# A change to a kernel

A Trainium2 kernel in raw Bass. Each change is traced through the code before it is run; then its result is given, and at the end why.

## The inputs

From the reference program:

~~~python
kernel_name = 'mk_conv_attn_hybrid_d2_conv_nhwc256_r4_432037'
~~~

The reference program's inputs, by name, type and shape:

~~~text
x: float32 [4, 16, 16, 64]
L0_conv_offset_w: float32 [3, 3, 64, 27]
L0_conv_offset_b: float32 [1, 1, 1, 27]
L0_conv_dcn_weight: float32 [64, 64, 3, 3]
L1_attn_w_qkv: float32 [768, 64]
L1_attn_w_out: float32 [64, 256]
L1_attn_b_out: float32 [64]
L1_attn_w1: float32 [256, 64]
L1_attn_wv: float32 [256, 64]
L1_attn_w2: float32 [64, 256]
L1_attn_ln1_g: float32 [64]
L1_attn_ln1_b: float32 [64]
L1_attn_ln2_g: float32 [64]
L1_attn_ln2_b: float32 [64]
L1_ffn_U_i: float32 [64, 64]
L1_ffn_V_i: float32 [64, 64]
L1_ffn_b_i: float32 [64]
L1_ffn_U_f: float32 [64, 64]
L1_ffn_V_f: float32 [64, 64]
L1_ffn_b_f: float32 [64]
L1_ffn_U_c: float32 [64, 64]
L1_ffn_V_c: float32 [64, 64]
L1_ffn_b_c: float32 [64]
L1_ffn_U_o: float32 [64, 64]
L1_ffn_V_o: float32 [64, 64]
L1_ffn_b_o: float32 [64]
~~~

## The kernel

This version passes the check below. Parts that the changes do not touch are left out, as marked.

~~~python
from contextlib import ExitStack
import numpy as np
import concourse.bass as bass
from concourse import mybir
F32 = mybir.dt.float32
BF16 = mybir.dt.bfloat16
ALU = mybir.AluOpType
ACT = mybir.ActivationFunctionType
AX = mybir.AxisListType
P = 128
B, SIDE, C = 4, 16, 64
N = SIDE * SIDE
TAPS = 9
OFFS = 3 * TAPS
HALVES = N // P
HEADS, HD = 8, 32
HG = HEADS * HD // P
HPG = HEADS // HG
DFF = 256
# ... lines 20 to 29 stand in the diff
CW_OB = CW_DW + TAPS * C
CW_END = CW_OB + 1
AW_QKV, AW_OUT, AW_W1, AW_WV = 0, 768, 768 + HG * C, 768 + HG * C + DFF
AW_W2 = AW_WV + DFF
AW_BO = AW_W2 + FT * C
AW_END = AW_BO + 1
LW_V, LW_U, LW_END = 0, 3 * C, 6 * C
VEC_BO, VEC_G1, VEC_B1, VEC_G2, VEC_B2 = range(5)
def hybrid_kernel(nc, x_fm2, x_fm, conv_w, attn_w, lstm_w, vecs, consts, out):
    ctx = ExitStack()
    with ctx:
        def sb(name, shape, dt=F32):
            return ctx.enter_context(nc.sbuf_tensor(name, shape, dt))
        def bank(name):
            return ctx.enter_context(nc.psum_tensor(name, [P, 512], F32))
        def sem(name):
            return ctx.enter_context(nc.semaphore(name))
        X2 = sb("X2", [P, 2, N])
        X = sb("X", [C, B, N])
        CW = sb("CW", [P, CW_END])
        AW = sb("AW", [P, AW_END])
        LW = sb("LW", [C + 1, LW_END])
        VEC = sb("VEC", [P, 5, C])
        K = sb("K", [P, K_END])
        ident = K[:, K_ID:K_ID + P]
        pair = K[:, K_PAIR:K_PAIR + P]
        head_mask = K[:, K_MASK:K_MASK + HPG]
        base = K[:, K_BASE:K_BASE + 36].rearrange("p (h k d) -> p h k d", h=2, d=2)
        grid = K[:, K_GRID:K_GRID + SIDE]
        OW = CW[:, CW_OW:CW_DW].rearrange("p (t o) -> p t o", t=TAPS)
# ... lines 60 to 69 left out
        OM = sb("OM", [2 * OFFS, 2, N])
        POS = sb("POS", [P, 2, B, TAPS, HALVES])
# ... lines 72 to 75 left out
        Z = sb("Z", [P, 2, B, TAPS, C])
# ... lines 77 to 81 left out
        Y = sb("Y", [P, NT, C])
        YB = sb("YB", [P, NT, C])
        TB = sb("TB", [P, NT, C])
        YF = sb("YF", [C, B, N])
        KF = sb("KF", [P, HG, B, N])
        V = sb("V", [P, B, HALVES, HEADS * HD])
        QB = sb("QB", [P, HG, B, HPG, TT])
        nmax = sb("nmax", [P, 2])
        rsum = sb("rsum", [P, 2])
        rinv = sb("rinv", [P, 2])
        E = sb("E", [P, 2, N])
        ET = sb("ET", [P, 2, HALVES, P])
        O = sb("O", [P, HG, B, TT])
        AY = sb("AY", [C, P])
        R1 = sb("R1", [P, C])
        R2 = sb("R2", [P, C])
        X1 = sb("X1", [P, C])
        GE = sb("GE", [P, FT, P])
        FF = sb("FF", [P, FT, P])
        st = sb("st", [P, 3, 6])
        mv = sb("mv", [P, 3, 2])
        rs = sb("rs", [P, 3, 1])
        half_neg = sb("half_neg", [P, NT])
        T1 = sb("T1", [P, NT, C])
        LN3 = sb("LN3", [P, C])
        XT = sb("XT", [C + 1, NT, B, TT])
        VW = sb("VW", [P, 3, C])
        UW = sb("UW", [C + 1, 3, C])
        H = sb("H", [P, STEPS, B])
        HF = sb("HF", [C, B, TT])
# ... lines 112 to 120 stand in the diff
        b_at = banks[1:4]
# ... lines 122 to 127 stand in the diff
        p_link = sem("p_link")
        gn_sent, gn_avg, gn_var, gn_rs, xn_done, xc_done = (sem(n) for n in (
            "gn_sent", "gn_avg", "gn_var", "gn_rs", "xn_done", "xc_done"))
        om_mm, om_sb, omt_done, mask_act, mask_done, dist, hat_abs, hat_act, hat_done = (sem(n) for n in (
            "om_mm", "om_sb", "omt_done", "mask_act", "mask_done", "dist", "hat_abs", "hat_act", "hat_done"))
        z_mm, z_sb, a_done, at_mm, at_sb, cv_mm, t0f_done = (sem(n) for n in (
            "z_mm", "z_sb", "a_done", "at_mm", "at_sb", "cv_mm", "t0f_done"))
        t0_mm, t0_sb, ln0_mv, ln0_rs, y_done, yt_mm, yf_done, kv_mm, kv_sb, yb_done = (sem(n) for n in (
            "t0_mm", "t0_sb", "ln0_mv", "ln0_rs", "y_done", "yt_mm", "yf_done", "kv_mm", "kv_sb", "yb_done"))
        q_mm, q_done, s_mm, s_max, e_done, e_inv, e_norm, et_mm, et_sb, pv_mm, o_done = (sem(n) for n in (
            "q_mm", "q_done", "s_mm", "s_max", "e_done", "e_inv", "e_norm", "et_mm", "et_sb", "pv_mm", "o_done"))
        y_mm, r_done, ay_done, h_mm, ge_done, ff_done, ff_mm, t_mv, t_rs, t1_done, ln3_done, xt_mm, xt_done = (
# ... lines 140 to 145 stand in the diff
        hf_done, out_mm, out_add, stored = (sem(n) for n in ("hf_done", "out_mm", "out_add", "stored"))
        block = ctx.enter_context(nc.Block())
# ... lines 148 to 165 stand in the diff
                n[0] += 1
                ins.then_inc(p_link, 1)
                pool.wait_ge(p_link, n[0])
            nc.gpsimd.memset(XN[:], 0.0).then_inc(zeroed, 1)
            nc.gpsimd.memset(half_neg[:], -0.5).then_inc(zeroed, 1)
            nc.gpsimd.memset(H[:], 0.0).then_inc(zeroed, 1)
            nc.gpsimd.memset(VW[:], 0.0).then_inc(zeroed, 1)
            nc.gpsimd.memset(XT[:], 1.0).then_inc(zeroed, 1)
# ... lines 174 to 180 stand in the diff
            nc.gpsimd.tensor_tensor(grs[:, :, 0], gvar[:, :, 0], half_neg[:, 0:2], ALU.pow).then_inc(gn_rs, 1)
            pool.wait_ge(ld_lw, 16)
            for g, s in ((0, 0.5), (1, 1.0), (2, 0.5)):
                nc.gpsimd.tensor_scalar(VW[0:C, g, :], LW[0:C, LW_V + C * g:LW_V + C * (g + 1)], 0.5 * s, None,
                                        ALU.mult).then_inc(lw_done, 1)
                nc.gpsimd.tensor_scalar(UW[:, g, :], LW[:, LW_U + C * g:LW_U + C * (g + 1)], s, None,
                                        ALU.mult).then_inc(lw_done, 1)
            pool.wait_ge(ln0_mv, NT)
            link(nc.gpsimd.tensor_scalar(rs0[:, :, 0], mv0[:, :, 1], LN_EPS, None, ALU.add))
            nc.gpsimd.tensor_tensor(rs0[:, :, 0], rs0[:, :, 0], half_neg[:], ALU.pow).then_inc(ln0_rs, 1)
            pool.wait_ge(ld_v, 16)
            pool.wait_ge(t0_sb, 1)
            nc.gpsimd.tensor_tensor(TB[:], T0[:], VEC[:, VEC_B2:VEC_B2 + 1, :].to_broadcast([P, NT, C]),
                                    ALU.add).then_inc(yb_done, 1)
# ... lines 195 to 212 stand in the diff
            pe.wait_ge(gn_sent, 2)
            nc.tensor.matmul(b_misc[:, 0:4], pair, gme[:].rearrange("p j s -> p (j s)"),
                             start=True, stop=True).then_inc(gn_avg, 1)
            pe.wait_ge(ld_cw, 16)
            pe.wait_ge(xn_done, 2)
            for t in range(TAPS):
                dy, dx = t // 3, t % 3
                mm = nc.tensor.matmul(b_om[0:2 * OFFS, :].rearrange("p (j y x) -> p j y x", j=2, y=SIDE), OW[:, t, :],
                                      XN[:, :, dy:dy + SIDE, dx:dx + SIDE], start=(t == 0), stop=(t == TAPS - 1))
            mm.then_inc(om_mm, 1)
            def z(i):
                b, pt = divmod(i, 2)
                r = slice(C * (b % 2), C * (b % 2) + C)
# ... lines 226 to 235 left out
            for i in range(4):
                j, h = divmod(i, 2)
                mm = nc.tensor.transpose(b_omt[:, 54 * i:54 * (i + 1)], OM[:, j, P * h:P * (h + 1)],
                                         ident[0:54, 0:54])
            mm.then_inc(omt_done, 1)
            for i in range(2, 2 * B):
                z(i)
            def turn(g):
# ... lines 244 to 249 left out
                for pt in range(2):
                    for h in range(HALVES):
                        q = 2 * pt + h
                        mm = nc.tensor.transpose(b_at[g % 3][:, P * q:P * (q + 1)],
                                                 A[:, g % 4, h, P * pt:P * (pt + 1)], ident)
                mm.then_inc(at_mm, 1)
            def gather(g):
# ... lines 257 to 260 left out
                for pt in range(2):
                    mm = nc.tensor.matmul(b_cv[b % 2][C * pt:C * (pt + 1), 0:N], Z[:, pt, b, k, :],
                                          AT[:, g % 4, pt, :, :], start=(k == 0), stop=(k == TAPS - 1))
                mm.then_inc(cv_mm, 1)
# ... lines 265 to 270 left out
            for n in range(NT):
                mm = nc.tensor.transpose(b_misc[:, C * n:C * (n + 1)], T0F[:, n, :, :].rearrange("p b t -> p (b t)"), ident[0:C, 0:C])
            mm.then_inc(t0_mm, 1)
            for i in range(2):
                for n in range(4 * i, 4 * i + 4):
                    pe.wait_ge(y_done, n + 1)
                    mm = nc.tensor.transpose(banks[1 + i][0:C, P * (n % 4):P * (n % 4 + 1)], Y[:, n, :], ident)
                mm.then_inc(yt_mm, 1)
            pe.wait_ge(ld_aw, 16)
            pe.wait_ge(yf_done, 2)
            for i in range(4):
                hg, m = divmod(i, 2)
                nc.tensor.matmul(banks[3 + i][:], AW[0:C, AW_QKV + 256 + P * hg:AW_QKV + 256 + P * (hg + 1)],
                                 YF[:, 2 * m:2 * m + 2, :], start=True, stop=True).then_inc(kv_mm, 1)
            for i in range(4):
                if i == 3:
                    pe.wait_ge(kv_sb, 1)
                bk = [banks[7], banks[1], banks[2], banks[3]][i]
                for h in range(HALVES):
                    mm = nc.tensor.matmul(bk[:, 256 * h:256 * (h + 1)], YF[:, i, P * h:P * (h + 1)],
# ... lines 291 to 388 stand in the diff
            act.dma_start(X[:], x_fm).then_inc(ld_x1, 16)
            act.dma_start(LW[:], lstm_w).then_inc(ld_lw, 16)
            act.wait_ge(gn_rs, 1)
            act.wait_ge(xn_done, 2)
            for j in range(2):
                nc.scalar.copy(XC[:, j, :].rearrange("p (y x) -> p y x", y=SIDE), XN[:, j, 1:SIDE + 1, 1:SIDE + 1]
                               ).then_inc(xc_done, 1)
            def z_out(i):
                b, pt = divmod(i, 2)
                for m in range(2):
                    act.wait_ge(z_mm, 2 * i + m + 1)
                    nc.scalar.copy(Z[:, pt, b, :, :].rearrange("p k f -> p (k f)")[:, 288 * m:288 * (m + 1)],
                                   b_z[2 * (i % 2) + m][:, 0:288]).then_inc(z_sb, 1)
            act.wait_ge(om_mm, 1)
            nc.scalar.activation(OM[:].rearrange("p j q -> p (j q)"), b_om[0:2 * OFFS, :], ACT.Identity, bias=OB
# ... lines 404 to 407 left out
            for i in range(4):
                j, h = divmod(i, 2)
                src = b_omt[:, 54 * i:54 * (i + 1)].rearrange("p (b o) -> p b o", b=2)[:, :, 18:27]
                nc.scalar.activation(MK[:, 2 * j:2 * j + 2, :, h], src, ACT.Tanh, scale=0.5).then_inc(mask_act, 1)
            for b in range(B):
# ... lines 413 to 416 left out
                nc.scalar.activation(v, v, ACT.Relu, bias=1.0, scale=-1.0).then_inc(hat_act, 1)
# ... lines 418 to 420 left out
            for g in range(len(GROUPS)):
# ... lines 422 to 424 left out
                nc.scalar.copy(AT[:, g % 4, :, :, :].rearrange("p a h q -> p (a h q)"), b_at[g % 3][:]
                               ).then_inc(at_sb, 1)
            act.wait_ge(t0_mm, 1)
            nc.scalar.copy(T0[:].rearrange("p n c -> p (n c)"), b_misc[:]).then_inc(t0_sb, 1)
            for i in range(2):
                act.wait_ge(yt_mm, i + 1)
                nc.scalar.copy(YF[:, :, P * i:P * (i + 1)].rearrange("p b (n t) -> p n b t", n=4),
                               banks[1 + i][0:C, :].rearrange("p (n b t) -> p n b t", n=4, b=B)).then_inc(yf_done, 1)
            for i in range(8):
                act.wait_ge(kv_mm, i + 1)
                if i < 4:
                    hg, m = divmod(i, 2)
                    nc.scalar.copy(KF[:, hg, 2 * m:2 * m + 2, :].rearrange("p b q -> p (b q)"), banks[3 + i][:]
                                   ).then_inc(kv_sb, 1)
# ... lines 439 to 472 stand in the diff
                n[0] += 1
                ins.then_inc(v_link, 1)
                dve.wait_ge(v_link, n[0])
            dve.wait_ge(ld_x, 16)
            for j in range(2):
                ins = nc.vector.bn_stats(gstat[:, j, :], X2[:, j, :])
            link(ins)
            for j in range(2):
                ins = nc.vector.bn_aggr(gmv[:, j, :], gstat[:, j, :])
            link(ins)
            nc.vector.tensor_copy(gme[:, :, 0:1], gmv[:, :, 0:1]).then_inc(gn_sent, 1)
            link(nc.vector.tensor_tensor(gsq[:], gmv[:, :, 0:1], gmv[:, :, 0:1], ALU.mult))
            nc.vector.tensor_tensor(gme[:, :, 1:2], gsq[:], gmv[:, :, 1:2], ALU.add).then_inc(gn_sent, 1)
            dve.wait_ge(gn_avg, 1)
            link(nc.vector.tensor_copy(gmv[:].rearrange("p j s -> p (j s)"), b_misc[:, 0:4]))
            link(nc.vector.tensor_tensor(gsq[:], gmv[:, :, 0:1], gmv[:, :, 0:1], ALU.mult))
            nc.vector.tensor_tensor(gvar[:], gmv[:, :, 1:2], gsq[:], ALU.subtract).then_inc(gn_var, 1)
            dve.wait_ge(zeroed, 1)
            dve.wait_ge(gn_rs, 1)
            for j in range(2):
                nc.vector.tensor_scalar(XN[:, j, 1:SIDE + 1, 1:SIDE + 1],
                                        X2[:, j, :].rearrange("p (y x) -> p y x", y=SIDE),
                                        gmv[:, j, 0:1], grs[:, j, :], ALU.subtract, ALU.mult).then_inc(xn_done, 1)
# ... lines 496 to 498 left out
            for i in range(4):
                j, h = divmod(i, 2)
                src = b_omt[:, 54 * i:54 * (i + 1)].rearrange("p (b o) -> p b o", b=2)[:, :, 0:18].rearrange(
                    "p b (k d) -> p b k d", d=2)
                for bb in range(2):
                    ins = nc.vector.tensor_tensor(POS[:, :, 2 * j + bb, :, h].rearrange("p d k -> p k d"),
# ... lines 505 to 509 left out
            for b in range(B):
                kh = TAPS * HALVES
                p_b = POS[:, :, b, :, :].rearrange("p d k h -> p d (k h)")
                nc.vector.tensor_tensor(HAT[:, :, b, :, :, :].rearrange("p d k h v -> p d (k h) v"),
                                        p_b[:, :, :, None].to_broadcast([P, 2, kh, SIDE]),
                                        grid[:, None, None, :].to_broadcast([P, 2, kh, SIDE]),
                                        ALU.subtract).then_inc(dist, 1)
# ... lines 517 to 521 left out
            def sampled(b):
# ... lines 523 to 525 left out
                low, high = (b_cv[b % 2][C * i:C * (i + 1), 0:N].rearrange("p (n t) -> p n t", t=TT) for i in range(2))
                nc.vector.tensor_tensor(T0F[:, :, b, :], low, X[:, b, :].rearrange("p (n t) -> p n t", t=TT), ALU.add
                                        ).then_inc(t0f_done, 1)
                dve.wait_ge(t0f_done, 2 * b + 1)
                nc.vector.tensor_tensor(T0F[:, :, b, :], high, T0F[:, :, b, :], ALU.add).then_inc(t0f_done, 1)
            for g, (b, k) in enumerate(GROUPS):
# ... lines 532 to 535 left out
                sh = [P, HALVES, SIDE, SIDE]
                nc.vector.tensor_tensor(A[:, g % 4, :, :].rearrange("p h (y x) -> p h y x", y=SIDE),
                                        HAT[:, 0, b, k, :, :, None].to_broadcast(sh),
                                        HAT[:, 1, b, k, :, None, :].to_broadcast(sh), ALU.mult).then_inc(a_done, 1)
# ... lines 540 to 543 left out
            for n in range(NT):
                ins = nc.vector.bn_stats(st0[:, n, :], T0[:, n, :])
            link(ins)
            for n in range(NT):
                nc.vector.bn_aggr(mv0[:, n, :], st0[:, n, :]).then_inc(ln0_mv, 1)
            dve.wait_ge(ln0_rs, 1)
            for n in range(NT):
# ... lines 551 to 643 stand in the diff
    k[p, K_ID + p] = 1.0
    k[:, K_PAIR:K_PAIR + P] = np.where(p[:, None] // 2 == p[None, :] // 2, 0.5, 0.0)
    k[:, K_MASK:K_MASK + HPG] = np.where(p[:, None] // HD == np.arange(HPG)[None, :], HD ** -0.5, 0.0)
    base = np.zeros((P, HALVES, TAPS, 2), np.float32)
    for h in range(HALVES):
# ... lines 649 to 654 left out
def packed(i):
    f = {n: np.asarray(a) for n, a in i.items()}
    x = f["x"].reshape(B // 2, 2, N, C)
    a = {}
    a["x_fm2"] = np.ascontiguousarray(x.transpose(1, 3, 0, 2).reshape(P, 2, N))
    a["x_fm"] = np.ascontiguousarray(f["x"].reshape(B, N, C).transpose(2, 0, 1))
# ... lines 661 to 663 left out
    for h in range(2):
        r = slice(C * h, C * (h + 1))
# ... lines 666 to 670 left out
    aw[0:C, AW_QKV:AW_OUT] = f["L1_attn_w_qkv"].T
# ... lines 672 to 696 left out
~~~

## The check

Each version is built for the chip and then run in the instruction-level simulator with its race detector on. The run must end, and the outputs must be finite and agree with the reference within bounds. A version can fail by a data race, a semaphore race, a deadlock, NaN or inf, wrong values, a read of memory that it has not written, or a refusal by the build. The simulator fills memory that was never written with NaN and refuses most reads of bytes that still belong to an earlier tile.

## Change 1, to the kernel above

~~~diff
--- before.py
+++ after.py
@@ -20,10 +20,12 @@
 FT = DFF // P
 TT = 32
 NT = N // TT
-STEPS = 32
+STEPS = TT
 CHUNK = 16
+LEAD = 38
+OUT_LAG = 2
 GN_EPS = LN_EPS = 1e-5
-FILL = 512
+STEP_COLS = 1800
 K_ID, K_PAIR, K_MASK, K_BASE, K_GRID = 0, 128, 256, 260, 296
 K_END = 312
 CW_OW, CW_DW = 0, TAPS * 2 * OFFS
@@ -112,9 +114,8 @@
         SA = sb("SA", [C, 2, B, 4])
         CS = sb("CS", [C, B, 4])
         TO = sb("TO", [C, B])
-        TC = sb("TC", [C, B])
         OUT = sb("OUT", [P, 2, C])
-        FB = sb("FB", [P, FILL], BF16)
+        FB = sb("FB", [P, 512], BF16)
         banks = [bank(f"bank{i}") for i in range(8)]
         b_misc, b_om, b_omt = banks[0], banks[1], banks[2]
         b_z = banks[3:7]
@@ -122,6 +123,8 @@
         b_cv = banks[4:6]
         b_ig, b_o, b_fill, b_s0, b_s1, b_et, b_pv, b_t = banks
         b_s = [b_s0, b_s1]
+        b_w = [b_pv, b_t]
+        TC = b_o[0:C, 256:256 + B]
         ld_x, ld_x1, ld_cw, ld_aw, ld_lw, ld_k, ld_v, zeroed = (sem(n) for n in (
             "ld_x", "ld_x1", "ld_cw", "ld_aw", "ld_lw", "ld_k", "ld_v", "zeroed"))
         v_link = sem("v_link")
@@ -140,6 +143,7 @@
             sem(n) for n in ("y_mm", "r_done", "ay_done", "h_mm", "ge_done", "ff_done", "ff_mm", "t_mv",
                              "t_rs", "t1_done", "ln3_done", "xt_mm", "xt_done"))
         t_link = sem("t_link")
+        st_done = sem("st_done")
         tp_link = sem("tp_link")
         lw_done, ig_mm, o_mm, gates, o_gate, u_done, cell, tanh_c, h_done = (sem(n) for n in (
             "lw_done", "ig_mm", "o_mm", "gates", "o_gate", "u_done", "cell", "tanh_c", "h_done"))
@@ -148,18 +152,28 @@
         GROUPS = [(b, k) for b in range(B) for k in range(TAPS)]
         UNITS = [(hg, b) for hg in range(HG) for b in range(B)]
         NU = len(UNITS)
-        VL, PL = 7, 5
+        LAST = NT * STEPS
+        def start(m):
+            return m * STEPS - LEAD
+        def at(g):
+            return [(m, g - start(m)) for m in range(NT) if -2 <= g - start(m) < LEAD]
+        def leaving(g):
+            m, o = divmod(g - OUT_LAG, STEPS)
+            return m - 1 if o == 0 and 1 <= m <= NT else None
+        EVERY = range(start(0) - 2, LAST + 8)
         @block.sync
         def _(sp):
             sp.dma_start(X2[:], x_fm2).then_inc(ld_x, 16)
             sp.dma_start(CW[:], conv_w).then_inc(ld_cw, 16)
             sp.dma_start(AW[:], attn_w).then_inc(ld_aw, 16)
             sp.dma_start(VEC[:], vecs.rearrange("(o v) c -> o v c", o=1).to_broadcast([P, 5, C])).then_inc(ld_v, 16)
-            with sp.Fori(0, NT) as n:
-                sp.wait_ge(out_add, n + 1)
+            for m in range(NT):
+                sp.wait_ge(out_add, m + 1)
+                if m >= 1:
+                    sp.wait_ge(stored, 16 * B * m)
                 for b in range(B):
-                    sp.dma_start(out[b, bass.ds(n * TT, TT), :], OUT[TT * b:TT * (b + 1), 0, :]).then_inc(stored, 16)
-                sp.wait_ge(stored, (n + 1) * (16 * B))
+                    sp.dma_start(out[b, m * TT:(m + 1) * TT, :], OUT[TT * b:TT * (b + 1), m % 2, :]).then_inc(stored, 16)
+            sp.wait_ge(stored, NT * 16 * B)
         @block.gpsimd
         def _(pool):
             def link(ins, n=[0]):
@@ -174,7 +188,8 @@
             nc.gpsimd.memset(SA[:], 1.0).then_inc(zeroed, 1)
             nc.gpsimd.memset(CS[:], 0.0).then_inc(zeroed, 1)
             nc.gpsimd.memset(FB[:], 0.0).then_inc(zeroed, 1)
-            pool.wait_ge(zeroed, 8)
+            nc.gpsimd.memset(QB[:], 0.0).then_inc(zeroed, 1)
+            pool.wait_ge(zeroed, 9)
             nc.gpsimd.memset(SA[:, :, :, 0], 0.0).then_inc(zeroed, 1)
             pool.wait_ge(gn_var, 1)
             link(nc.gpsimd.tensor_scalar(gvar[:], gvar[:], GN_EPS, None, ALU.add))
@@ -195,18 +210,23 @@
             pool.wait_ge(y_done, NT)
             nc.gpsimd.tensor_tensor(YB[:], Y[:], VEC[:, VEC_BO:VEC_BO + 1, :].to_broadcast([P, NT, C]),
                                     ALU.add).then_inc(yb_done, 1)
-            with pool.Fori(0, NT) as n:
-                for j in range(3):
-                    pool.wait_ge(t_mv, n * 3 + (j + 1))
-                    nc.gpsimd.tensor_scalar(rs[:, j, :], mv[:, j, 1:2], LN_EPS, None, ALU.add).then_inc(tp_link, 1)
-                    pool.wait_ge(tp_link, n * 3 + (j + 1))
-                    nc.gpsimd.tensor_tensor(rs[:, j, :], rs[:, j, :], half_neg[:, 0:1], ALU.pow).then_inc(t_rs, 1)
-            with pool.Fori(0, NT) as n:
-                pool.wait_ge(out_mm, n)
-                pool.wait_ge(h_done, n * STEPS + STEPS)
-                nc.gpsimd.tensor_copy(HF[:, :, 0:STEPS - 1], H[0:C, 1:STEPS, :].rearrange("p s b -> p b s")
-                                      ).then_inc(hf_done, 1)
-                nc.gpsimd.tensor_copy(HF[:, :, STEPS - 1], H[0:C, 0, :]).then_inc(hf_done, 1)
+            for g in EVERY:
+                for m, o in at(g):
+                    if o in (24, 29, 32):
+                        j = (24, 29, 32).index(o)
+                        i = 3 * m + j + 1
+                        pool.wait_ge(t_mv, i)
+                        nc.gpsimd.tensor_scalar(rs[:, j, :], mv[:, j, 1:2], LN_EPS, None, ALU.add).then_inc(tp_link, 1)
+                        pool.wait_ge(tp_link, i)
+                        nc.gpsimd.tensor_tensor(rs[:, j, :], rs[:, j, :], half_neg[:, 0:1], ALU.pow).then_inc(t_rs, 1)
+                if g > 0 and g % STEPS == 0 and g <= LAST:
+                    m = g // STEPS - 1
+                    if m >= 1:
+                        pool.wait_ge(out_mm, m)
+                    pool.wait_ge(h_done, g)
+                    nc.gpsimd.tensor_copy(HF[:, :, 0:STEPS - 1], H[0:C, 1:STEPS, :].rearrange("p s b -> p b s")
+                                          ).then_inc(hf_done, 1)
+                    nc.gpsimd.tensor_copy(HF[:, :, STEPS - 1], H[0:C, 0, :]).then_inc(hf_done, 1)
         @block.tensor
         def _(pe):
             pe.wait_ge(ld_k, 16)
@@ -291,98 +311,147 @@
                                           AW[0:C, AW_QKV + 512:AW_QKV + 768], start=True, stop=True)
                 mm.then_inc(kv_mm, 1)
             pe.wait_ge(kv_sb, 8)
-            with pe.Fori(0, NT) as n:
-                pe.wait_ge(xt_done, n)
+            def queries(m):
+                if m >= 1:
+                    pe.wait_ge(et_sb, NU * m)
                 for hg in range(HG):
-                    mm = nc.tensor.matmul(b_t[:, P * hg:P * (hg + 1)], AW[0:C, AW_QKV + P * hg:AW_QKV + P * (hg + 1)],
-                                          YF[:, :, bass.ds(n * TT, TT)], start=True, stop=True)
+                    mm = nc.tensor.matmul(b_et[:, P * hg:P * (hg + 1)], AW[0:C, AW_QKV + P * hg:AW_QKV + P * (hg + 1)],
+                                          YF[:, :, TT * m:TT * (m + 1)], start=True, stop=True)
                 mm.then_inc(q_mm, 1)
-                def scores(u):
-                    hg, b = UNITS[u]
-                    if u == 0:
-                        pe.wait_ge(q_done, n * HG + HG)
-                    if u >= 2:
-                        pe.wait_ge(e_done, n * NU + (u - 1))
-                    nc.tensor.matmul(b_s[u % 2][:, 0:N], QB[:, hg, b, :, :].rearrange("p h t -> p (h t)"), KF[:, hg, b, :],
-                                     start=True, stop=True).then_inc(s_mm, 1)
-                def turn_probs(u):
-                    pe.wait_ge(e_norm, n * NU + (u + 1))
-                    if u >= 1:
-                        pe.wait_ge(et_sb, n * NU + u)
-                    for h in range(HALVES):
-                        mm = nc.tensor.transpose(b_et[:, P * h:P * (h + 1)], E[:, u % 2, P * h:P * (h + 1)], ident)
-                    mm.then_inc(et_mm, 1)
-                def weigh(u):
-                    hg, b = UNITS[u]
-                    pe.wait_ge(et_sb, n * NU + (u + 1))
-                    if u == B:
-                        pe.wait_ge(o_done, n * NU + HPG)
-                    for h in range(HALVES):
-                        mm = nc.tensor.matmul(b_pv[:, P * b:P * (b + 1)], V[:, b, h, P * hg:P * (hg + 1)],
-                                              ET[:, u % 2, h, :], start=(h == 0), stop=(h == HALVES - 1),
-                                              skip_group_check=True)
-                    mm.then_inc(pv_mm, 1)
-                for u in range(NU + 2):
-                    if u < NU:
-                        scores(u)
-                    if 1 <= u <= NU:
-                        turn_probs(u - 1)
-                    if u >= 2:
-                        weigh(u - 2)
-                pe.wait_ge(o_done, n * NU + NU)
+                return 4 * HG * P
+            def scores(m, u):
+                hg, b = UNITS[u]
+                i = NU * m + u
+                if b == 0:
+                    pe.wait_ge(q_done, NU * m + HPG * (hg + 1))
+                if i >= 2:
+                    pe.wait_ge(e_done, i - 1)
+                nc.tensor.matmul(b_s[i % 2][:, 0:N], QB[:, hg, b, :, :].rearrange("p h t -> p (h t)"), KF[:, hg, b, :],
+                                 start=True, stop=True).then_inc(s_mm, 1)
+                return 4 * N
+            def turn_probs(m, u):
+                i = NU * m + u
+                if u == 0:
+                    pe.wait_ge(q_done, NU * (m + 1))
+                elif i >= 1:
+                    pe.wait_ge(et_sb, i)
+                pe.wait_ge(e_norm, i + 1)
+                for h in range(HALVES):
+                    mm = nc.tensor.transpose(b_et[:, P * h:P * (h + 1)], E[:, i % 2, P * h:P * (h + 1)], ident)
+                mm.then_inc(et_mm, 1)
+                return 4 * P
+            def weigh(m, u):
+                hg, b = UNITS[u]
+                i = NU * m + u
+                pe.wait_ge(et_sb, i + 1)
+                if u == 0 and m >= 1:
+                    pe.wait_ge(o_done, NU * (m - 1) + HPG)
+                if u == B and m >= 1:
+                    pe.wait_ge(xt_done, m)
+                if u == B and m >= 2:
+                    pe.wait_ge(out_add, m - 1)
+                for h in range(HALVES):
+                    mm = nc.tensor.matmul(b_w[hg][:, P * b:P * (b + 1)], V[:, b, h, P * hg:P * (hg + 1)],
+                                          ET[:, i % 2, h, :], start=(h == 0), stop=(h == HALVES - 1),
+                                          skip_group_check=True)
+                mm.then_inc(pv_mm, 1)
+                return 4 * HALVES * P
+            def project(m):
+                pe.wait_ge(o_done, NU * (m + 1))
                 for hg in range(HG):
-                    nc.tensor.matmul(b_t[:, 0:C], O[:, hg, :, :].rearrange("p b t -> p (b t)"), AW[:, AW_OUT + C * hg:AW_OUT + C * (hg + 1)],
-                                     start=(hg == 0), stop=(hg == HG - 1))
+                    nc.tensor.matmul(b_t[:, 0:C], O[:, hg, :, :].rearrange("p b t -> p (b t)"),
+                                     AW[:, AW_OUT + C * hg:AW_OUT + C * (hg + 1)], start=(hg == 0), stop=(hg == HG - 1))
                 for hg in range(HG):
                     mm = nc.tensor.matmul(b_t[0:C, P:2 * P], AW[:, AW_OUT + C * hg:AW_OUT + C * (hg + 1)],
                                           O[:, hg, :, :], start=(hg == 0), stop=(hg == HG - 1))
                 mm.then_inc(y_mm, 1)
-                pe.wait_ge(ay_done, n + 1)
-                pe.wait_ge(r_done, n * 2 + 1)
-                for m in range(2 * FT):
-                    mm = nc.tensor.matmul(b_t[:, P * m:P * (m + 1)], AW[0:C, AW_W1 + P * m:AW_W1 + P * (m + 1)],
+                return 4 * HG * 2 * P
+            def widen(m):
+                pe.wait_ge(ay_done, m + 1)
+                pe.wait_ge(r_done, 2 * m + 1)
+                for j in range(2 * FT):
+                    mm = nc.tensor.matmul(b_t[:, P * j:P * (j + 1)], AW[0:C, AW_W1 + P * j:AW_W1 + P * (j + 1)],
                                           AY[:], start=True, stop=True)
                 mm.then_inc(h_mm, 1)
-                pe.wait_ge(ff_done, n + 1)
-                for m in range(FT):
-                    mm = nc.tensor.matmul(b_t[:, 0:C], FF[:, m, :], AW[:, AW_W2 + C * m:AW_W2 + C * (m + 1)],
-                                          start=(m == 0), stop=(m == FT - 1))
+                return 4 * 2 * FT * P
+            def narrow(m):
+                pe.wait_ge(ff_done, m + 1)
+                for j in range(FT):
+                    mm = nc.tensor.matmul(b_t[:, 0:C], FF[:, j, :], AW[:, AW_W2 + C * j:AW_W2 + C * (j + 1)],
+                                          start=(j == 0), stop=(j == FT - 1))
                 mm.then_inc(ff_mm, 1)
-                pe.wait_ge(ln3_done, n + 1)
+                return 4 * FT * P
+            def turn_input(m):
+                pe.wait_ge(ln3_done, m + 1)
                 nc.tensor.transpose(b_t[0:C, 0:P], LN3[:], ident).then_inc(xt_mm, 1)
-            pe.wait_ge(lw_done, 6)
-            pe.wait_ge(xt_done, NT)
-            pe.wait_ge(zeroed, 9)
-            def preload(n, c, g, dst, width, off, start):
+                return 2 * P
+            def turn_states(m):
+                pe.wait_ge(hf_done, 2 * (m + 1))
+                pe.wait_ge(xt_done, min(m + 2, NT))
+                nc.tensor.transpose(b_t[:, 0:C], HF[:].rearrange("p b s -> p (b s)"), ident[0:C, 0:C]).then_inc(out_mm, 1)
+                return 2 * P
+            def beside(g):
+                cols = 0
+                for m, o in at(g):
+                    if o == -2:
+                        cols += queries(m)
+                    if o in range(0, 2 * NU, 2):
+                        cols += scores(m, o // 2)
+                    if o in range(3, 3 + 2 * NU, 2):
+                        cols += turn_probs(m, (o - 3) // 2)
+                    if o in range(5, 5 + 2 * NU, 2):
+                        cols += weigh(m, (o - 5) // 2)
+                    if o == 22:
+                        cols += project(m)
+                    if o == 24:
+                        cols += widen(m)
+                    if o == 27:
+                        cols += narrow(m)
+                    if o == 34:
+                        cols += turn_input(m)
+                if leaving(g) is not None:
+                    cols += turn_states(leaving(g))
+                return cols
+            def preload(s, gate, dst, width, off, first):
+                m, c = divmod(s // CHUNK, STEPS // CHUNK)
                 o = dst[0:C, 0:CHUNK * width].rearrange("p (s q) -> p s q", q=width)[:, :, off:off + B]
-                r = XT[:, n, :, CHUNK * c:CHUNK * (c + 1)].rearrange("p b s -> p s b")
-                return nc.tensor.matmul(o, UW[:, g, :], r, start=start, stop=True, skip_group_check=True)
-            def fill(k):
-                for _ in range(k):
-                    nc.tensor.matmul(b_fill[:, 0:FILL], FB[:, 0:P], FB[:], start=True, stop=True)
-            fill(10)
-            with pe.Fori(0, NT) as n:
-                for s in range(STEPS):
-                    t = n * STEPS + s
-                    c, sc = divmod(s, CHUNK)
+                r = XT[:, m, :, CHUNK * c:CHUNK * (c + 1)].rearrange("p b s -> p s b")
+                nc.tensor.matmul(o, UW[:, gate, :], r, start=first, stop=True, skip_group_check=True)
+            def preload_ig(s):
+                if s >= 1:
+                    pe.wait_ge(gates, s)
+                pe.wait_ge(xt_done, s // STEPS + 1)
+                preload(s, 0, b_ig, 2 * B, 0, True)
+                preload(s, 1, b_ig, 2 * B, B, False)
+            def fill(cols):
+                while cols >= 128:
+                    n = min(cols, 512)
+                    nc.tensor.matmul(b_fill[:, 0:n], FB[:, 0:P], FB[:, 0:n], start=True, stop=True)
+                    cols -= n
+            for g in EVERY:
+                if g == 0:
+                    pe.wait_ge(lw_done, 6)
+                    pe.wait_ge(zeroed, 10)
+                    preload_ig(0)
+                if 0 <= g < LAST:
+                    sc = g % CHUNK
+                    if g >= 1:
+                        pe.wait_ge(h_done, g)
+                    for gate in range(2):
+                        mm = nc.tensor.matmul(b_ig[0:C, 8 * sc + 4 * gate:8 * sc + 4 * gate + 4], VW[:, gate, :],
+                                              H[:, g % STEPS, :], start=False, stop=True, skip_group_check=True)
+                    mm.then_inc(ig_mm, 1)
                     if sc == 0:
-                        pe.wait_ge(gates, t)
-                        preload(n, c, 0, b_ig, 2 * B, 0, True)
-                        preload(n, c, 1, b_ig, 2 * B, B, False)
-                        pe.wait_ge(o_gate, t)
-                        preload(n, c, 2, b_o, B, 0, True)
-                    pe.wait_ge(h_done, t)
-                    for g in range(2):
-                        mm = nc.tensor.matmul(b_ig[0:C, 8 * sc + 4 * g:8 * sc + 4 * g + 4], VW[:, g, :], H[:, s, :],
-                                              start=False, stop=True, skip_group_check=True)
-                    mm.then_inc(ig_mm, 1)
-                    nc.tensor.matmul(b_o[0:C, 4 * sc:4 * sc + 4], VW[:, 2, :], H[:, s, :], start=False, stop=True,
-                                     skip_group_check=True).then_inc(o_mm, 1)
-                    if sc < CHUNK - 1:
-                        fill(3)
-                pe.wait_ge(hf_done, n * 2 + 2)
-                pe.wait_ge(out_add, n)
-                nc.tensor.transpose(b_t[:, 0:C], HF[:].rearrange("p b s -> p (b s)"), ident[0:C, 0:C]).then_inc(out_mm, 1)
+                        preload(g, 2, b_o, B, 0, True)
+                    nc.tensor.matmul(b_o[0:C, 4 * sc:4 * sc + 4], VW[:, 2, :], H[:, g % STEPS, :], start=False,
+                                     stop=True, skip_group_check=True).then_inc(o_mm, 1)
+                cols = beside(g)
+                if 0 <= g < LAST:
+                    if (g + 1) % CHUNK == 0 and g + 1 < LAST:
+                        fill(STEP_COLS // 3 - cols)
+                        preload_ig(g + 1)
+                    else:
+                        fill(STEP_COLS - cols)
         @block.scalar
         def _(act):
             act.dma_start(K[:], consts).then_inc(ld_k, 16)
@@ -439,34 +508,50 @@
                 else:
                     bk = [banks[7], banks[1], banks[2], banks[3]][i - 4]
                     nc.scalar.copy(V[:, i - 4, :, :].rearrange("p h d -> p (h d)"), bk[:]).then_inc(kv_sb, 1)
-            with act.Fori(0, NT) as n:
-                def turned_out(u):
-                    act.wait_ge(et_mm, n * NU + (u + 1))
-                    if u >= 2:
-                        act.wait_ge(pv_mm, n * NU + (u - 1))
-                    nc.scalar.copy(ET[:, u % 2, :, :].rearrange("p h q -> p (h q)"), b_et[:, 0:N]).then_inc(et_sb, 1)
-                for u in range(NU):
-                    act.wait_ge(s_max, n * NU + (u + 1))
-                    if u >= 2:
-                        act.wait_ge(et_mm, n * NU + (u - 1))
-                    nc.scalar.activation(E[:, u % 2, :], b_s[u % 2][:, 0:N], ACT.Exp, bias=nmax[:, u % 2:u % 2 + 1],
-                                         accum_out=rsum[:, u % 2:u % 2 + 1]).then_inc(e_done, 1)
-                    if u >= 1:
-                        turned_out(u - 1)
-                turned_out(NU - 1)
-                act.wait_ge(h_mm, n + 1)
-                nc.scalar.activation(GE[:].rearrange("p m q -> p (m q)"), b_t[:, 0:FT * P], ACT.Gelu).then_inc(ge_done, 1)
-            with act.Fori(0, NT) as n:
-                for s in range(STEPS):
-                    t = n * STEPS + s
-                    sc = s % CHUNK
-                    act.wait_ge(ig_mm, t + 1)
+            def blocks(m, hg):
+                act.wait_ge(q_mm, m + 1)
+                if m >= 1:
+                    act.wait_ge(s_mm, NU * m)
+                for h in range(HPG):
+                    r = slice(HD * h, HD * (h + 1))
+                    nc.scalar.mul(QB[r, hg, :, h, :], b_et[r, P * hg:P * (hg + 1)].rearrange("p (b t) -> p b t", b=B),
+                                  HD ** -0.5).then_inc(q_done, 1)
+            def exponents(m, u):
+                i = NU * m + u
+                act.wait_ge(s_max, i + 1)
+                if i >= 2:
+                    act.wait_ge(et_mm, i - 1)
+                nc.scalar.activation(E[:, i % 2, :], b_s[i % 2][:, 0:N], ACT.Exp, bias=nmax[:, i % 2:i % 2 + 1],
+                                     accum_out=rsum[:, i % 2:i % 2 + 1]).then_inc(e_done, 1)
+            def turned(m, u):
+                i = NU * m + u
+                act.wait_ge(et_mm, i + 1)
+                if i >= 2:
+                    act.wait_ge(pv_mm, i - 1)
+                nc.scalar.copy(ET[:, i % 2, :, :].rearrange("p h q -> p (h q)"), b_et[:, 0:N]).then_inc(et_sb, 1)
+            def gelu(m):
+                act.wait_ge(h_mm, m + 1)
+                nc.scalar.activation(GE[:].rearrange("p j q -> p (j q)"), b_t[:, 0:FT * P], ACT.Gelu).then_inc(ge_done, 1)
+            act.wait_ge(zeroed, 10)
+            for g in EVERY:
+                if 0 <= g < LAST:
+                    sc = g % CHUNK
+                    act.wait_ge(ig_mm, g + 1)
                     nc.scalar.activation(SA[:, :, :, 2], b_ig[0:C, 8 * sc:8 * sc + 8].rearrange("p (g b) -> p g b", g=2),
                                          ACT.Tanh).then_inc(gates, 1)
-                    act.wait_ge(o_mm, t + 1)
+                    act.wait_ge(o_mm, g + 1)
                     nc.scalar.activation(TO[:], b_o[0:C, 4 * sc:4 * sc + 4], ACT.Tanh).then_inc(o_gate, 1)
-                    act.wait_ge(cell, t + 1)
-                    nc.scalar.activation(TC[:], CS[:, :, 3], ACT.Tanh, scale=0.5).then_inc(tanh_c, 1)
+                    act.wait_ge(cell, g + 1)
+                    nc.scalar.activation(TC, CS[:, :, 3], ACT.Tanh, scale=0.5).then_inc(tanh_c, 1)
+                for m, o in at(g):
+                    if o in (-1, 0):
+                        blocks(m, o + 1)
+                    if o in range(1, 1 + 2 * NU, 2):
+                        exponents(m, (o - 1) // 2)
+                    if o in range(4, 4 + 2 * NU, 2):
+                        turned(m, (o - 4) // 2)
+                    if o == 25:
+                        gelu(m)
         @block.vector
         def _(dve):
             def link(ins, n=[0]):
@@ -551,93 +636,136 @@
                 nc.vector.tensor_scalar(Y[:, n, :], T0[:, n, :], mv0[:, n, 0:1], rs0[:, n, :], ALU.subtract,
                                         ALU.mult).then_inc(y_done, 1)
             dve.wait_ge(yb_done, 2)
-            with dve.Fori(0, NT) as n:
-                dve.wait_ge(q_mm, n + 1)
-                for hg in range(HG):
-                    nc.vector.tensor_tensor(
-                        QB[:, hg], b_t[:, P * hg:P * (hg + 1)].rearrange("p (b t) -> p b t", b=B)[:, :, None, :].to_broadcast(
-                            [P, B, HPG, TT]),
-                        head_mask[:, None, :, None].to_broadcast([P, B, HPG, TT]), ALU.mult).then_inc(q_done, 1)
-                def largest(u):
-                    dve.wait_ge(s_mm, n * NU + (u + 1))
-                    nc.vector.tensor_reduce(nmax[:, u % 2:u % 2 + 1], b_s[u % 2][:, 0:N], AX.X, ALU.max, negate=True
-                                            ).then_inc(s_max, 1)
-                def normalised(u):
-                    dve.wait_ge(e_done, n * NU + (u + 1))
-                    nc.vector.reciprocal(rinv[:, u % 2:u % 2 + 1], rsum[:, u % 2:u % 2 + 1]).then_inc(e_inv, 1)
-                    dve.wait_ge(e_inv, n * NU + (u + 1))
-                    nc.vector.tensor_scalar(E[:, u % 2, :], E[:, u % 2, :], rinv[:, u % 2:u % 2 + 1], None, ALU.mult
-                                            ).then_inc(e_norm, 1)
-                def heads_out(hg):
-                    dve.wait_ge(pv_mm, n * NU + B * (hg + 1))
-                    for h in range(HPG):
-                        r = slice(HD * h, HD * (h + 1))
-                        nc.vector.tensor_copy(O[r, hg, :, :], b_pv[r, :].rearrange("p (b h t) -> p b h t", b=B, h=HPG)[:, :, h, :]
-                                              ).then_inc(o_done, 1)
-                for u in range(NU + 1):
-                    if u < NU:
-                        largest(u)
-                    if u >= 1:
-                        normalised(u - 1)
-                    if u == B + 2:
-                        heads_out(0)
-                heads_out(1)
-                def tail_link(ins, k):
-                    ins.then_inc(t_link, 1)
-                    dve.wait_ge(t_link, n * VL + (k + 1))
-                def stats(j, src, k):
-                    tail_link(nc.vector.bn_stats(st[:, j, :], src), k)
-                    nc.vector.bn_aggr(mv[:, j, :], st[:, j, :]).then_inc(t_mv, 1)
-                    dve.wait_ge(t_rs, n * 3 + (j + 1))
-                dve.wait_ge(y_mm, n + 1)
-                nc.vector.tensor_scalar(AY[:], b_t[0:C, P:2 * P], AW[0:C, AW_BO:AW_BO + 1], None, ALU.add).then_inc(ay_done, 1)
-                nc.vector.tensor_tensor(R1[:], b_t[:, 0:C], YB[:, n, :], ALU.add).then_inc(r_done, 1)
-                dve.wait_ge(r_done, n * 2 + 1)
-                stats(0, R1[:], 0)
-                tail_link(nc.vector.tensor_scalar(X1[:], R1[:], mv[:, 0, 0:1], rs[:, 0, :], ALU.subtract, ALU.mult), 1)
-                tail_link(nc.vector.tensor_tensor(X1[:], X1[:], VEC[:, VEC_G1, :], ALU.mult), 2)
-                nc.vector.tensor_tensor(X1[:], X1[:], VEC[:, VEC_B1, :], ALU.add)
-                dve.wait_ge(ge_done, n + 1)
-                nc.vector.tensor_tensor(FF[:].rearrange("p m q -> p (m q)"), b_t[:, FT * P:2 * FT * P],
-                                        GE[:].rearrange("p m q -> p (m q)"), ALU.mult).then_inc(ff_done, 1)
-                dve.wait_ge(ff_done, n + 1)
-                dve.wait_ge(ff_mm, n + 1)
-                nc.vector.tensor_tensor(R2[:], b_t[:, 0:C], X1[:], ALU.add).then_inc(r_done, 1)
-                dve.wait_ge(r_done, n * 2 + 2)
-                stats(1, R2[:], 3)
-                tail_link(nc.vector.tensor_scalar(R2[:], R2[:], mv[:, 1, 0:1], rs[:, 1, :], ALU.subtract, ALU.mult), 4)
-                tail_link(nc.vector.tensor_tensor(R2[:], R2[:], VEC[:, VEC_G2, :], ALU.mult), 5)
-                nc.vector.tensor_tensor(T1[:, n, :], R2[:], TB[:, n, :], ALU.add).then_inc(t1_done, 1)
-                dve.wait_ge(t1_done, n + 1)
-                stats(2, T1[:, n, :], 6)
-                nc.vector.tensor_scalar(LN3[:], T1[:, n, :], mv[:, 2, 0:1], rs[:, 2, :], ALU.subtract, ALU.mult
-                                        ).then_inc(ln3_done, 1)
-                dve.wait_ge(xt_mm, n + 1)
-                nc.vector.tensor_copy(XT[0:C, n, :, :].rearrange("p b t -> p (b t)"), b_t[0:C, 0:P]).then_inc(xt_done, 1)
-            with dve.Fori(0, NT) as n:
-                for s in range(STEPS):
-                    t = n * STEPS + s
-                    nc.vector.scalar_tensor_tensor(out=SA[:, 0, :, 3], in0=H[0:C, s, :], scalar=0.5, in1=CS[:, :, 3],
-                                                   op0=ALU.mult, op1=ALU.mult).then_inc(u_done, 1)
-                    dve.wait_ge(gates, t + 1)
-                    dve.wait_ge(u_done, t + 1)
+            def largest(m, u):
+                i = NU * m + u
+                dve.wait_ge(s_mm, i + 1)
+                nc.vector.tensor_reduce(nmax[:, i % 2:i % 2 + 1], b_s[i % 2][:, 0:N], AX.X, ALU.max, negate=True
+                                        ).then_inc(s_max, 1)
+            def inverse_sum(m, u):
+                i = NU * m + u
+                dve.wait_ge(e_done, i + 1)
+                nc.vector.reciprocal(rinv[:, i % 2:i % 2 + 1], rsum[:, i % 2:i % 2 + 1]).then_inc(e_inv, 1)
+            def normalised(m, u):
+                i = NU * m + u
+                dve.wait_ge(e_inv, i + 1)
+                nc.vector.tensor_scalar(E[:, i % 2, :], E[:, i % 2, :], rinv[:, i % 2:i % 2 + 1], None, ALU.mult
+                                        ).then_inc(e_norm, 1)
+            def head_out(m, hg, h):
+                dve.wait_ge(pv_mm, NU * m + B * (hg + 1))
+                r = slice(HD * h, HD * (h + 1))
+                nc.vector.tensor_copy(O[r, hg, :, :], b_w[hg][r, :].rearrange("p (b h t) -> p b h t", b=B, h=HPG)[:, :, h, :]
+                                      ).then_inc(o_done, 1)
+            def norm_stats(m, j, src):
+                nc.vector.bn_stats(st[:, j, :], src).then_inc(st_done, 1)
+            def norm_aggr(m, j):
+                dve.wait_ge(st_done, 3 * m + j + 1)
+                nc.vector.bn_aggr(mv[:, j, :], st[:, j, :]).then_inc(t_mv, 1)
+            def norm_apply(m, j, dst, src):
+                dve.wait_ge(t_rs, 3 * m + j + 1)
+                return nc.vector.tensor_scalar(dst, src, mv[:, j, 0:1], rs[:, j, :], ALU.subtract, ALU.mult)
+            def first(g):
+                for m, o in at(g):
+                    if o in range(1, 1 + 2 * NU, 2):
+                        largest(m, (o - 1) // 2)
+                    if o in range(2, 2 + 2 * NU, 2):
+                        inverse_sum(m, (o - 2) // 2)
+                    if o == 23:
+                        dve.wait_ge(y_mm, m + 1)
+                        nc.vector.tensor_scalar(AY[:], b_t[0:C, P:2 * P], AW[0:C, AW_BO:AW_BO + 1], None, ALU.add
+                                                ).then_inc(ay_done, 1)
+                    if o == 25:
+                        norm_apply(m, 0, X1[:], R1[:]).then_inc(t_link, 1)
+                    if o == 26:
+                        dve.wait_ge(ge_done, m + 1)
+                        nc.vector.tensor_tensor(FF[:].rearrange("p j q -> p (j q)"), b_t[:, FT * P:2 * FT * P],
+                                                GE[:].rearrange("p j q -> p (j q)"), ALU.mult).then_inc(ff_done, 1)
+                    if o == 28:
+                        dve.wait_ge(ff_mm, m + 1)
+                        dve.wait_ge(t_link, 5 * m + 3)
+                        nc.vector.tensor_tensor(R2[:], b_t[:, 0:C], X1[:], ALU.add).then_inc(r_done, 1)
+                    if o == 30:
+                        norm_apply(m, 1, R2[:], R2[:]).then_inc(t_link, 1)
+                    if o == 31:
+                        dve.wait_ge(t_link, 5 * m + 5)
+                        nc.vector.tensor_tensor(T1[:, m, :], R2[:], TB[:, m, :], ALU.add).then_inc(t1_done, 1)
+                    if o == 33:
+                        norm_apply(m, 2, LN3[:], T1[:, m, :]).then_inc(ln3_done, 1)
+                    if o == 36:
+                        dve.wait_ge(xt_mm, m + 1)
+                        nc.vector.tensor_copy(XT[0:C, m, :, :].rearrange("p b t -> p (b t)"), b_t[0:C, 0:P]
+                                              ).then_inc(xt_done, 1)
+                if leaving(g - 1) is not None:
+                    m = leaving(g - 1)
+                    dve.wait_ge(out_mm, m + 1)
+                    if m >= 2:
+                        dve.wait_ge(stored, 16 * B * (m - 1))
+                    nc.vector.scalar_tensor_tensor(out=OUT[:, m % 2, :], in0=b_t[:, 0:C], scalar=0.5, in1=T1[:, m, :],
+                                                   op0=ALU.mult, op1=ALU.add).then_inc(out_add, 1)
+            def second(g):
+                for m, o in at(g):
+                    if o in range(2, 2 + 2 * NU, 2):
+                        normalised(m, (o - 2) // 2)
+                    if o == 20:
+                        head_out(m, 1, 0)
+                        head_out(m, 1, 1)
+                    if o == 21:
+                        head_out(m, 1, 3)
+                    if o == 23:
+                        nc.vector.tensor_tensor(R1[:], b_t[:, 0:C], YB[:, m, :], ALU.add).then_inc(r_done, 1)
+                    if o == 24:
+                        norm_aggr(m, 0)
+                    if o == 29:
+                        norm_aggr(m, 1)
+                    if o == 32:
+                        norm_aggr(m, 2)
+            def third(g):
+                for m, o in at(g):
+                    if o in range(12, 12 + HPG):
+                        head_out(m, 0, o - 12)
+                    if o == 20:
+                        head_out(m, 1, 2)
+                    if o == 23:
+                        dve.wait_ge(r_done, 2 * m + 1)
+                        norm_stats(m, 0, R1[:])
+                    if o == 25:
+                        dve.wait_ge(t_link, 5 * m + 1)
+                        nc.vector.tensor_tensor(X1[:], X1[:], VEC[:, VEC_G1, :], ALU.mult).then_inc(t_link, 1)
+                    if o == 26:
+                        dve.wait_ge(t_link, 5 * m + 2)
+                        nc.vector.tensor_tensor(X1[:], X1[:], VEC[:, VEC_B1, :], ALU.add).then_inc(t_link, 1)
+                    if o == 28:
+                        dve.wait_ge(r_done, 2 * m + 2)
+                        norm_stats(m, 1, R2[:])
+                    if o == 30:
+                        dve.wait_ge(t_link, 5 * m + 4)
+                        nc.vector.tensor_tensor(R2[:], R2[:], VEC[:, VEC_G2, :], ALU.mult).then_inc(t_link, 1)
+                    if o == 31:
+                        dve.wait_ge(t1_done, m + 1)
+                        norm_stats(m, 2, T1[:, m, :])
+            for g in EVERY:
+                cell_step = 0 <= g < LAST
+                first(g)
+                if cell_step:
+                    if g >= 1:
+                        dve.wait_ge(h_done, g)
+                    nc.vector.scalar_tensor_tensor(out=SA[:, 0, :, 3], in0=H[0:C, g % STEPS, :], scalar=0.5,
+                                                   in1=CS[:, :, 3], op0=ALU.mult, op1=ALU.mult).then_inc(u_done, 1)
+                second(g)
+                if cell_step:
+                    dve.wait_ge(gates, g + 1)
+                    dve.wait_ge(u_done, g + 1)
                     nc.vector.tensor_tensor_scan(CS[:].rearrange("p b q -> p (b q)"),
                                                  SA[:, 0, :, :].rearrange("p b q -> p (b q)"),
                                                  SA[:, 1, :, :].rearrange("p b q -> p (b q)"), 0.0,
                                                  op0=ALU.add, op1=ALU.mult).then_inc(cell, 1)
-                    if s == 0:
-                        dve.wait_ge(hf_done, n * 2)
-                    if s == STEPS - 1:
-                        pass
-                    dve.wait_ge(o_gate, t + 1)
-                    dve.wait_ge(tanh_c, t + 1)
-                    nc.vector.scalar_tensor_tensor(out=H[0:C, (s + 1) % STEPS, :], in0=TO[:], scalar=1.0, in1=TC[:],
+                third(g)
+                if cell_step:
+                    dve.wait_ge(tanh_c, g + 1)
+                    dve.wait_ge(o_gate, g + 1)
+                    if g % STEPS == 0 and g >= STEPS:
+                        dve.wait_ge(hf_done, 2 * (g // STEPS))
+                    nc.vector.scalar_tensor_tensor(out=H[0:C, (g + 1) % STEPS, :], in0=TO[:], scalar=1.0, in1=TC,
                                                    op0=ALU.add, op1=ALU.mult).then_inc(h_done, 1)
-                    dve.wait_ge(h_done, t + 1)
-                dve.wait_ge(out_mm, n + 1)
-                dve.wait_ge(stored, n * (16 * B))
-                nc.vector.scalar_tensor_tensor(out=OUT[:, 0, :], in0=b_t[:, 0:C], scalar=0.5, in1=T1[:, n, :],
-                                               op0=ALU.mult, op1=ALU.add).then_inc(out_add, 1)
 def shape_constants():
     k = np.zeros((P, K_END), np.float32)
     p = np.arange(P)
~~~

### Trace

1. The hunks, in order.
 - Constants: STEPS = TT = 32, LEAD = 38, OUT_LAG = 2, STEP_COLS replaces FILL.
 - Buffers: SBUF `TC` goes; `TC = b_o[0:C, 256:256 + B]` in bank 1; `b_w = [b_pv, b_t]` is banks 6 and 7.
 - Semaphore `st_done` added; helpers `start`, `at`, `leaving`, `EVERY` added.
 - sync: static loop, OUT slot m % 2.
 - gpsimd: QB memset, `zeroed` reaches 10; rs and HF work placed by g.
 - PE, ACT, DVE: attention of block m interleaved with LSTM steps; queries move from b_t to b_et; QB is written by ACT per head; hg 1 of the weighted sum goes to b_t.

2. Schedule. NT = 256/32 = 8, LAST = 256, start(m) = 32m - 38, EVERY = -40..263. Block 0 has o = -2 at g = -40, and block m has o = 36 at g = 32m - 2. Blocks m and m+1 overlap while o_m = 30..37, which is o_{m+1} = -2..5. `leaving(34)` is 0, `leaving(258)` is 7, and negative g gives None. All 8 outputs leave, the last added by DVE at g = 259.

3. QB. Who writes the off-diagonal zeros? `nc.gpsimd.memset(QB[:], 0.0)` does; memsets number 9, then the SA column makes 10. ACT waits `zeroed, 10` before its loop. `blocks` writes QB[32h:32h+32, hg, :, h, :], shape [32,4,32], from the same partitions of b_et, scaled by 32^-0.5: the same block diagonal as the old mask. q_done rises 4 per hg, 8 per block. Scores wait 8m+4 for hg 0 and 8m+8 for hg 1. Overwriting waits `s_mm, NU * m`, so old readers are done.

4. b_et (bank 5). queries(m) waits et_sb 8m, so every previous probability copy has left. turn_probs(m,0) waits q_done 8(m+1), after ACT's last query read; later units wait et_sb i. ACT is the only reader. Closed.

5. Score pipeline with i = 8m + u. Scores(i) waits e_done i-1, so bank i%2 has been read by ACT, whose read itself followed s_max. exponents(i) waits et_mm i-1, so E and rsum of i-2 are free: that transpose followed e_norm, which followed e_inv. nmax is rewritten only after s_mm i+1, hence after e_done i-1. turned(i) waits pv_mm i-1 for ET. The wrap from i = 7 to 8 uses the same global i, so block edges need nothing more.

6. b_pv and b_t. Does weigh of hg 0 overwrite values still being read? weigh(m,0) waits o_done 8(m-1)+4, and DVE counts the four hg 0 heads (o = 12..15) before the hg 1 heads (o = 20, 20, 20, 21). That is enough. For hg 1 at o = 13, PE waits xt_done m and, from m = 2, out_add m-1. The former ends block m-1's use of bank 7; the latter ends the read for output m-2, transposed at o = 8 of block m. Block 1 has no output before it: output 0 is transposed at g = 34, block 2's o = 8.

7. Bank 7 inside a block: project waits o_done 8(m+1); widen waits ay_done m+1 and r_done 2m+1; FF on DVE waits ge_done, so it does not meet gelu's read; narrow waits ff_done; turn_input waits ln3_done, which follows the R2 read on DVE. turn_states(m) waits xt_done min(m+2, 8). For m = 7 it overwrites b_t[:,0:64] that out_add 7 reads at g = 227, with no direct wait. It waits hf_done 16, which follows h_done 256, incremented by a later DVE instruction. The Trainium skill says VectorE is strict FIFO, so the read has ended.

8. TC in PSUM. ScalarE may write fp32 there, and the DVE instruction has one PSUM input (`TC`) with `TO` in SBUF: the skill's PSUM page allows one. The concern is a bank 1 collision. PE writes b_o after h_done g; ACT reads after o_mm g+1 and then writes TC after cell g+1; DVE reads after tanh_c g+1 and raises h_done g+1; only then does PE write again, the `preload(g, 2, ...)` included. One engine at a time. The preload's start clears bits, not data, and TC is consumed before it. PSUM page: ScalarE writes leave the bits alone.

9. b_ig. `preload_ig(g + 1)` runs at the end of step g and waits gates g+1, so ACT's last read of the old chunk is over. It waits xt_done (g+1)//32 + 1; for g+1 = 32, xt_done 2 comes from DVE at g = 30. For step 0, xt_done 1 comes at g = -2. The first preload starts the bank; the second finds its columns' bits clear and overwrites; the recurrent matmuls then add.

10. HF and H. Pool at g = 32k waits h_done 32k and out_mm k-1, then copies slots 1..31 and 0. DVE at that g waits hf_done 2k before writing slot 1; k = 1 gives 2. PE waits hf_done 2(m+1). At g = 256 Pool waits out_mm 7, issued at g = 226.

11. Norms. t_mv, st_done and t_rs run as 3m+j+1; the calls at o = 24, 29, 32 precede those of block m+1. t_link rises five per block (o = 25, 25, 26, 30, 30), and the waits 5m+1, +2, +3, +4, +5 match. X1's last add is waited on before R2; T1 is waited by t1_done before stats and before LN3. LN3's previous reader ended at xt_mm, waited by DVE at o = 36.

12. Deadlock. Could DVE's `first(g)` need something PE issues later? largest at 2u+1 needs PE's 2u; inverse sum at 2u+2 needs ACT's 2u+1; y_mm at 23 needs 22; ff_mm at 28 needs 27; xt_mm at 36 needs 34; out_mm needs g-1. PE's beside work needs DVE, ACT or Pool work of a smaller g. ACT's exponents need s_max of the same g, which DVE emits before its cell step, while ACT's cell waits are met by that same DVE step. Pool's t_rs at o = 24 needs DVE's `second` of that g, and DVE asks for it only at 25. HF at g needs h_done from g-1. No cycle appears.

13. OUT. SP waits stored 64m before issuing batch m, so only one batch is in flight. DVE for m = 2 waits 64, batch 0; slot reuse is exact and the thresholds are unambiguous.

14. FB and fills: [P,512] bf16, zeroed awaited at g = 0, widths 128..512, into bank 2, never read; bank 2's V copy was covered by kv_sb 8. Negative columns run no loop. DVE's first read of H and CS follows `yb_done`, which Pool raises after its memsets.

15. Weighing: no certain fault and no possible one was found. The riskiest new access is TC in b_o's bank, closed by `dve.wait_ge(tanh_c, g + 1)` together with PE's `pe.wait_ge(h_done, g)`; next is the shared b_t, closed by xt_done and out_add. The forecast is that the version passes.

Verdict before the run: it passes the check (chance of passing: 88 in 100).

### Result

The version passed the check.

## Why change 1 passed

A near version failed with a semaphore race:

~~~text
SemaphoreRace: DVE (I-6791) waits for semaphore $181 stored >= 64, which can be met by SP (I-57) (incremented it to 16), SP (I-58) (incremented it to 32), SP (I-59) (incremented it to 48), SP (I-60) (incremented it to 64) and also by SP (I-62) (incremented it to 80), SP (I-63) (incremented it to 96), SP (I-64) (incremented it to 112), SP (I-65) (incremented it to 128): on hardware the wait may pass after either.
~~~

From that version to this one:

~~~diff
--- before.py
+++ after.py
@@ -170,4 +170,6 @@
             for m in range(NT):
                 sp.wait_ge(out_add, m + 1)
+                if m >= 1:
+                    sp.wait_ge(stored, 16 * B * m)
                 for b in range(B):
                     sp.dma_start(out[b, m * TT:(m + 1) * TT, :], OUT[TT * b:TT * (b + 1), m % 2, :]).then_inc(stored, 16)
~~~

The easiest place to break is the reuse of the two OUT slots. DVE refills slot `m % 2` after `dve.wait_ge(stored, 16 * B * (m - 1))`, which for m = 2 is 64, the four stores of block 0. All stores share the one semaphore `stored`.

The near version lacks SP's `sp.wait_ge(stored, 16 * B * m)`. SP is then held only by `out_add`, so block 1's four stores can be in flight with block 0's. The message names this: the wait for 64 can be met by I-57 to I-60, and also by I-62 to I-65. The rule comes from the message, and the Trainium skill's DMA page gives the reason: with two DMAs in flight on one semaphore, a later one's early engine completions can fill the count.

With the line, batch 1 is issued only after 64, batch 2 after 128, and so on. The count cannot pass 64m before batch m is issued, so 64 means block 0 has left. The old loop held the same order with its closing `sp.wait_ge(stored, (n + 1) * (16 * B))`.

On a chip the near version could overwrite slot 0 while block 0's stores still read it; not run.

The trace in hindsight. The forecast was right. Step 13 decided it: "SP waits stored 64m before issuing batch m, so only one batch is in flight" is the line that the near version lacks. Recounted: each batch adds 4 × 16 = 64, eight batches give 512, and SP's final wait is `NT * 16 * B` = 512. The pass agrees with the orders traced for banks 1, 5, 6 and 7 and with the absence of a deadlock in step 12, in the simulator only. Step 15 ranked TC in b_o's bank as the riskiest access, while the near run shows a narrower margin at `stored`.

To carry over. When a store loop is loosened to double-buffer and one semaphore counts every store, check that the issuer cannot start the next batch before the count a slot's writer waits for is complete. A threshold that a later batch's increments can reach does not show that the earlier batch has left.
